# A change to a kernel

A Trainium2 kernel in raw Bass. Each change is traced through the code before it is run; then its result is given, and at the end why.

## The inputs

From the reference program:

~~~python
kernel_name = 'mk_xattn_seq_d2_seqx_r8_bc8aa5'
~~~

The reference program's inputs, by name, type and shape:

~~~text
x: float32 [8, 256, 128]
ctx_1024: float32 [8, 256, 128]
mask_Bx1x1xS2_if1: int32 [8, 1, 1, 256]
mask_Bx1xSxS2_if1: int32 [8, 1, 256, 256]
L0_xattn_Wq: float32 [128, 128]
L0_xattn_bq: float32 [128]
L0_xattn_Wk: float32 [128, 128]
L0_xattn_bk: float32 [128]
L0_xattn_Wv: float32 [128, 128]
L0_xattn_bv: float32 [128]
L0_xattn_Wo: float32 [128, 128]
L0_xattn_bo: float32 [128]
L0_xattn_ln1_g: float32 [128]
L0_xattn_ln1_b: float32 [128]
L0_xattn_W1: float32 [128, 512]
L0_xattn_b1: float32 [512]
L0_xattn_W2: float32 [512, 128]
L0_xattn_b2: float32 [128]
L0_xattn_ln2_g: float32 [128]
L0_xattn_ln2_b: float32 [128]
L1_xattn_sa_wq: float32 [128, 128]
L1_xattn_sa_bq: float32 [128]
L1_xattn_sa_wk: float32 [128, 128]
L1_xattn_sa_bk: float32 [128]
L1_xattn_sa_wv: float32 [128, 128]
L1_xattn_sa_bv: float32 [128]
L1_xattn_sa_wo: float32 [128, 128]
L1_xattn_sa_bo: float32 [128]
L1_xattn_ca_wq: float32 [128, 128]
L1_xattn_ca_bq: float32 [128]
L1_xattn_ca_wk: float32 [128, 128]
L1_xattn_ca_bk: float32 [128]
L1_xattn_ca_wv: float32 [128, 128]
L1_xattn_ca_bv: float32 [128]
L1_xattn_ca_wo: float32 [128, 128]
L1_xattn_ca_bo: float32 [128]
L1_xattn_ffn_w1: float32 [512, 128]
L1_xattn_ffn_b1: float32 [512]
L1_xattn_ffn_w2: float32 [128, 512]
L1_xattn_ffn_b2: float32 [128]
L1_xattn_ln1_g: float32 [128]
L1_xattn_ln1_b: float32 [128]
L1_xattn_ln2_g: float32 [128]
L1_xattn_ln2_b: float32 [128]
L1_xattn_ln3_g: float32 [128]
L1_xattn_ln3_b: float32 [128]
~~~

## The kernel

This version passes the check below. Parts that the changes do not touch are left out, as marked.

~~~python
import numpy as np
import concourse.bass as bass
from concourse import mybir
from contextlib import ExitStack
f32 = mybir.dt.float32
bf16 = mybir.dt.bfloat16
i32 = mybir.dt.int32
ALU = mybir.AluOpType
ACT = mybir.ActivationFunctionType
AX = mybir.AxisListType
BATCHES, TOKENS, D = 8, 256, 128
HEADS, DK, FF = 16, 8, 512
P = 128
TILES = TOKENS // P
CHUNKS = FF // P
PAIRS = HEADS // 2
LAYERS = 3
CAUSAL, SELF, CROSS = range(LAYERS)
EPS = 1e-5
BIG = float(2 ** 100)
SCALE = float(1 / np.sqrt(np.float32(DK)))
Q_PARTS = [0, 0, 0, 1, 1, 2]
K_PARTS = [0, 1, 2, 0, 1, 0]
TERMS = len(Q_PARTS)
MAX_ROW = 1 + TERMS * DK
ROWS_S = MAX_ROW
ROWS_T = MAX_ROW + 3
VW = DK + 1
VCOLS = HEADS * VW + 16
LOOP_FROM, LOOP_TO = 3, 7
STEPS = 16
UNITS = [12, 16, 16]
BQ, BK, BO = 0, 3, 6
B2, B1 = 9, 11
NCOL = B1 + 2 * CHUNKS
BV, LNG, LNB = 0, 3, 8
NROW = 13
LN_OUT = {CAUSAL: 0, SELF: 2, CROSS: 3}
LN_TAIL = {CAUSAL: 1, CROSS: 4}
FFN = {CAUSAL: 0, CROSS: 1}
class Batch:
    def __init__(self, reg, off):
        self.reg, self.off = reg, off
# ... lines 44 to 47 left out
def exists(b):
    return isinstance(b, Batch) or 0 <= b < BATCHES
def value(b, per=1, plus=0):
    if isinstance(b, Batch):
        return b.reg * per + (b.off * per + plus)
    return b * per + plus
class Signals:
    def __init__(self, sem, names, by=1):
        self.sem, self.names, self.by = sem, list(names), by
    def upto(self, b, name):
        n = len(self.names)
        return self.sem, value(b, n * self.by, (self.names.index(name) + 1) * self.by)
# ... lines 60 to 64 left out
def units(l, g, step):
    n = UNITS[l] // 2
    at = step - 8 * g
    return [u + g * n for u in range(n) if at == u * 8 // n] if 0 <= at < 8 else []
# ... lines 69 to 75 left out
def attention_program(nc, x, ctx, key_mask, self_mask, w4, w1, w2, bias_col, bias_row, out, mask_rows):
    es = ExitStack()
    with es:
        def sb(name, shape, dt=f32):
            return es.enter_context(nc.sbuf_tensor(name, shape, dt))
        def sem(name):
            return es.enter_context(nc.semaphore(name))
        def signals(name, names, by=1):
            return Signals(sem(name), names, by)
        def per_layer(name, names, by=1):
            return [signals(f"{name}{l}", names(l) if callable(names) else names, by) for l in range(LAYERS)]
# ... lines 87 to 98 left out
        eps = sb("eps", [P, TILES])
        km_int = sb("km_int", [BATCHES, TOKENS], i32)
        km_bias = sb("km_bias", [BATCHES, TOKENS], bf16)
        q_stack = [sb(f"q_stack{l}", [ROWS_T, HEADS, TOKENS], bf16) for l in range(LAYERS)]
        k_stack = [sb(f"k_stack{l}", [ROWS_T, HEADS, TOKENS], bf16) for l in range(LAYERS)]
        v_sb = [sb(f"v_sb{l}", [P, TILES, VCOLS]) for l in range(LAYERS)]
        neg_max = [sb(f"neg_max{l}", [P, TILES, HEADS]) for l in range(LAYERS)]
        max_rest = [sb(f"max_rest{l}", [P, TILES, HEADS]) for l in range(LAYERS)]
# ... lines 107 to 115 left out
        mean_var = [sb(f"mean_var{l}", [P, TILES, 2]) for l in range(LAYERS)]
        var_eps = [sb(f"var_eps{l}", [P, TILES]) for l in range(LAYERS)]
        rstd = [sb(f"rstd{l}", [P, TILES]) for l in range(LAYERS)]
        centred = [sb(f"centred{l}", [P, TILES, D]) for l in range(LAYERS)]
        x1 = [sb(f"x1_{l}", [P, TILES, D]) for l in range(LAYERS)]
        x2 = [sb(f"x2_{l}", [P, TILES, D]) for l in range(LAYERS)]
# ... lines 122 to 133 left out
        in_t = [sb(f"in_t{l}", [P, 2, TOKENS]) for l in range(LAYERS)]
        qk = [sb(f"qk{l}", [P, 2 * TOKENS]) for l in range(LAYERS)]
        qk_rest = [sb(f"qk_rest{l}", [P, 2 * TOKENS]) for l in range(LAYERS)]
        qk_part = [sb(f"qk_part{l}", [P, 3, 2 * TOKENS], bf16) for l in range(LAYERS)]
        sm_int = sb("sm_int", [P, TILES, TOKENS], i32)
        sm_q = sb("sm_q", [P, TILES, TOKENS], bf16)
        sm_k = sb("sm_k", [P, TILES, TOKENS], bf16)
        p_sb = sb("p_sb", [P, TILES, HEADS, TOKENS])
        bank = [es.enter_context(nc.psum_tensor(f"bank{n}", [P, 512], f32)) for n in range(8)]
        S_BANK, T_BANK = bank[0:2], bank[2:4]
        O_BANK, M_BANK, OUT_BANK, TAIL_BANK = bank[4:8]
        loaded = [sem(f"loaded{n}") for n in range(6)]
        consts = signals("consts", ["memsets", "selects", "mask"])
        made = sem("made")
        mask_saved = sem("mask_saved")
        x_loaded = sem("x_loaded")
        ctx_loaded = {CAUSAL: sem("ctx_loaded0"), CROSS: sem("ctx_loaded2")}
        resid_loaded = sem("resid_loaded")
        sm_loaded = sem("sm_loaded")
        out_stored = sem("out_stored")
        stacked = [sem(f"stacked{l}") for l in range(LAYERS)]
        STACKED = [2 * TERMS * 16, 2 * TERMS * 16, (2 * TERMS + 1) * 16]
        s_written = per_layer("s_written", lambda l: range(UNITS[l]))
        s_read = per_layer("s_read", lambda l: range(UNITS[l]))
        t_written = per_layer("t_written", lambda l: range(UNITS[l]))
# ... lines 159 to 167 left out
        out_dve = per_layer("out_dve", lambda l: ["recip0"] + ["keep0"] * (l == CAUSAL) + [
            "norm0", "recip1", "norm1", "add", "stats", "aggr", "centre0", "centre1", "norm_a", "norm_b"])
        out_pool = per_layer("out_pool", ["eps", "pow"])
        tail_pe = per_layer("tail_pe", ["x", "up0", "up1", "down", "back"])
        tail_act = per_layer("tail_act", ["x", "up0", "up1", "down"])
        tail_dve = per_layer("tail_dve", ["add", "stats", "aggr", "centre0", "centre1", "norm_a", "norm_b"])
        tail_pool = per_layer("tail_pool", ["eps", "pow"])
        prep_pe = per_layer("prep_pe", lambda l: ["in", "qk", "v"] + ["mask"] * (l == SELF))
        prep_act = per_layer("prep_act", lambda l: ["in", "qk"] + ["mask"] * (l == SELF))
        prep_dve = per_layer("prep_dve", ["v", "part1", "part2"])
        prep_pool = per_layer("prep_pool", ["rest", "part3"])
        mask_q = signals("mask_q", ["bias"])
        resid_kept = {SELF: signals("resid_kept1", ["copy"]), CROSS: signals("resid_kept2", ["copy"])}
        def iterations(eng, slot):
            for i in range(-1, LOOP_FROM):
                for s in range(3):
                    slot(i, s)
            with eng.Fori(LOOP_FROM, LOOP_TO) as reg:
                for s in range(3):
                    slot(Batch(reg, 0), s)
            for i in range(LOOP_TO, BATCHES + LAYERS):
                for s in range(3):
                    slot(i, s)
        def earlier_slot(i, s):
            while True:
                i, s = (i, s - 1) if s else (i - 1, 2)
                if isinstance(i, Batch):
# ... lines 195 to 201 left out
        def _(sp):
# ... lines 203 to 205 left out
            def tokens(a, b):
                at = bass.ds(value(b), 1) if isinstance(b, Batch) else slice(b, b + 1)
                return a[at, :, :].rearrange("a (t p) d -> (a p) t d", p=P)
            def load_prepare0(b):
                if isinstance(b, Batch) or b > 0:
                    sp.wait_ge(*prep_pe[CAUSAL].upto(b - 1, "in"))
                sp.dma_start(x_in[:], tokens(x, b)).then_inc(x_loaded, 16)
                sp.dma_start(ctx_in[CAUSAL][:], tokens(ctx, b)).then_inc(ctx_loaded[CAUSAL], 16)
            def stack(l, b):
                for part, of in (("part1", prep_dve), ("part2", prep_dve), ("part3", prep_pool)):
                    sp.wait_ge(*of[l].upto(b, part))
                    n = int(part[-1]) - 1
                    if n == 0 and l == CROSS:
                        at = bass.ds(value(b), 1) if isinstance(b, Batch) else slice(b, b + 1)
                        sp.dma_start(k_stack[l][0:1, :, :],
                                     mask_rows[at, :].rearrange("(a h) k -> a h k", a=1)
                                     .broadcast_to([1, HEADS, TOKENS])).then_inc(stacked[l], 16)
                    for st, parts, c in ((q_stack, Q_PARTS, 0), (k_stack, K_PARTS, 1)):
                        for t in range(TERMS):
                            if parts[t] == n:
                                sp.dma_start(st[l][1 + DK * t:1 + DK * (t + 1), :, :],
                                             qk_part[l][:, n, c * TOKENS:(c + 1) * TOKENS])\
                                    .then_inc(stacked[l], 16)
            def max_dma(l, b, g):
                sp.wait_ge(*max_copied[l].upto(b, g))
                sp.dma_start(q_stack[l][MAX_ROW:MAX_ROW + 3, 8 * g:8 * g + 8, :],
                             max_rows[l][:, g, :]).then_inc(max_in[l][g].sem, 16)
            def slot(i, s):
                (l, b), (ln, bn), (lo, bo), (lt, bt) = slot_tasks(i, s)
                first = not isinstance(i, Batch) and i == -1
                if s == 0 and exists(i + 1) and not first:
                    load_prepare0(i + 1)
                if s == 0 and exists(i):
                    sp.dma_start(resid[CAUSAL][:], tokens(x, i)).then_inc(resid_loaded, 16)
                if s == 1 and exists(i):
                    at = bass.ds(value(i), 1) if isinstance(i, Batch) else slice(i, i + 1)
                    sp.dma_start(sm_int[:], self_mask[at, :, :].rearrange("a (t p) k -> (a p) t k", p=P))\
                        .then_inc(sm_loaded, 16)
                if s == 2 and exists(i - 1):
                    if isinstance(i, Batch) or i > 1:
                        sp.wait_ge(*prep_pe[CROSS].upto(i - 2, "in"))
                    sp.dma_start(ctx_in[CROSS][:], tokens(ctx, i - 1)).then_inc(ctx_loaded[CROSS], 16)
                if exists(b):
                    max_dma(l, b, 1)
                if s == 1 and exists(bt):
                    sp.wait_ge(*tail_dve[CROSS].upto(bt, "norm_b"))
                    sp.dma_start(tokens(out, bt), x2[CROSS][:]).then_inc(out_stored, 16)
                if s == 0 and exists(bt):
                    stack(CROSS, bt)
                if exists(bn):
                    max_dma(ln, bn, 0)
                if s == 1 and exists(i + 1):
                    stack(CAUSAL, i + 1)
                if s == 2 and exists(bt):
                    stack(SELF, bt)
            sp.dma_start(km_int[:], key_mask).then_inc(loaded[5], 16)
# ... lines 262 to 271 left out
        def _(pe):
# ... lines 273 to 275 left out
                    pe.wait_ge(*last_read[name][0].upto(*last_read[name][1:]))
            def scores(l, b, u):
                if u == 0:
                    pe.wait_ge(stacked[l], value(b, STACKED[l], STACKED[l]))
                    if l == SELF:
                        pe.wait_ge(*mask_q.upto(b, "bias"))
                if u >= 2:
                    pe.wait_ge(*s_read[l].upto(b, u - 2))
# ... lines 284 to 374 left out
            def out_heads(l, b):
                bank_free("out")
                two_turns(OUT_BANK, lambda t: heads[l][:, t, :]).then_inc(out_pe[l].sem, 1)
                last_read["out"] = (out_act[l], b, "heads")
            def out_wo(l, b):
                bank_free("out")
                nc.tensor.matmul(OUT_BANK[:, 0:TOKENS], w4_sb[:, 4 * l + 3, :], heads_t[l][:],
                                 start=True, stop=True).then_inc(out_pe[l].sem, 1)
                last_read["out"] = (out_act[l], b, "wo")
            def out_back(l, b):
                bank_free("out")
                two_turns(OUT_BANK, lambda t: y_t[l][:, t * P:(t + 1) * P]).then_inc(out_pe[l].sem, 1)
                last_read["out"] = (out_dve[l], b, "add")
            def tail_x(l, b):
                bank_free("tail")
                pe.wait_ge(*out_dve[l].upto(b, "norm_b"))
                two_turns(TAIL_BANK, lambda t: x1[l][:, t, :]).then_inc(tail_pe[l].sem, 1)
                last_read["tail"] = (tail_act[l], b, "x")
            def tail_up(l, b, n):
                bank_free("tail")
                for c in range(2):
                    mm = nc.tensor.matmul(TAIL_BANK[:, c * TOKENS:(c + 1) * TOKENS],
                                          w1_sb[:, FFN[l], (2 * n + c) * P:(2 * n + c + 1) * P], x1_t[l][:],
                                          start=True, stop=True)
                mm.then_inc(tail_pe[l].sem, 1)
                last_read["tail"] = (tail_act[l], b, f"up{n}")
            def tail_down(l, b):
                bank_free("tail")
                for c in range(CHUNKS):
                    mm = nc.tensor.matmul(TAIL_BANK[:, 0:TOKENS], w2_sb[:, FFN[l], c, :], hid_t[l][:, c, :],
                                          start=(c == 0), stop=(c == CHUNKS - 1))
                mm.then_inc(tail_pe[l].sem, 1)
                last_read["tail"] = (tail_act[l], b, "down")
            def tail_back(l, b):
                bank_free("tail")
                two_turns(TAIL_BANK, lambda t: z_t[l][:, t * P:(t + 1) * P]).then_inc(tail_pe[l].sem, 1)
                last_read["tail"] = (tail_dve[l], b, "add")
            def prep_in(l, b):
                bank_free("tail")
                if l == CAUSAL:
                    pe.wait_ge(x_loaded, value(b, 16, 16))
                    src = x_in
                elif l == SELF:
                    pe.wait_ge(*tail_dve[CAUSAL].upto(b, "norm_b"))
                    src = x2[CAUSAL]
                else:
                    pe.wait_ge(*out_dve[SELF].upto(b, "norm_b"))
                    src = x1[SELF]
                mm = two_turns(TAIL_BANK, lambda t: src[:, t, :])
                if l != SELF:
                    pe.wait_ge(ctx_loaded[l], value(b, 16, 16))
                    mm = two_turns(TAIL_BANK[:, TOKENS:2 * TOKENS], lambda t: ctx_in[l][:, t, :])
                mm.then_inc(prep_pe[l].sem, 1)
                last_read["tail"] = (prep_act[l], b, "in")
            def prep_qk(l, b):
                bank_free("tail")
                for c in range(2):
                    mm = nc.tensor.matmul(TAIL_BANK[:, c * TOKENS:(c + 1) * TOKENS], w4_sb[:, 4 * l + c, :],
                                          in_t[l][:, 0 if l == SELF else c, :], start=True, stop=True)
                mm.then_inc(prep_pe[l].sem, 1)
                last_read["tail"] = (prep_act[l], b, "qk")
            def prep_v(l, b):
                bank_free("tail")
                kv = 0 if l == SELF else 1
                for kt in range(TILES):
                    mm = nc.tensor.matmul(TAIL_BANK[:, kt * D:(kt + 1) * D], in_t[l][:, kv, kt * P:(kt + 1) * P],
                                          w4_sb[:, 4 * l + 2, :], start=True, stop=True)
                mm.then_inc(prep_pe[l].sem, 1)
                last_read["tail"] = (prep_dve[l], b, "v")
            def prep_mask(b):
                bank_free("tail")
                pe.wait_ge(*mask_q.upto(b, "bias"))
                for kt in range(TILES):
                    for qt in range(TILES):
                        mm = nc.tensor.transpose(
                            TAIL_BANK[:, :].bitcast(bf16)[:, kt * TOKENS + qt * P:kt * TOKENS + (qt + 1) * P],
                            sm_q[:, qt, kt * P:(kt + 1) * P], ident_b[:])
                mm.then_inc(prep_pe[SELF].sem, 1)
                last_read["tail"] = (prep_act[SELF], b, "mask")
            def slot(i, s):
                (l, b), (ln, bn), (lo, bo), (lt, bt) = slot_tasks(i, s)
                for t in range(STEPS):
# ... lines 457 to 478 left out
                            out_wo(lo, bo)
                        if t == 11:
                            out_back(lo, bo)
                    if exists(bt) and lt in FFN:
                        if t == 0:
                            tail_x(lt, bt)
                        if t == 1:
                            tail_up(lt, bt, 0)
                        if t == 3:
                            tail_up(lt, bt, 1)
                        if t == 5:
                            tail_down(lt, bt)
                        if t == 6:
                            tail_back(lt, bt)
                    if exists(bt) and lt == CAUSAL:
                        if t == 11:
                            prep_in(SELF, bt)
                        if t == 12:
                            prep_qk(SELF, bt)
                        if t == 13:
                            prep_v(SELF, bt)
                        if t == 14:
                            prep_mask(bt)
                    if exists(bt) and lt == SELF:
                        if t == 1:
                            prep_in(CROSS, bt)
                        if t == 3:
                            prep_qk(CROSS, bt)
                        if t == 5:
                            prep_v(CROSS, bt)
                    if s == 1 and exists(i + 1):
                        if t == 8:
                            prep_in(CAUSAL, i + 1)
                        if t == 10:
                            prep_qk(CAUSAL, i + 1)
                        if t == 12:
                            prep_v(CAUSAL, i + 1)
            for n in range(5):
                if n != 4:
                    pe.wait_ge(loaded[n], 16)
# ... lines 519 to 538 left out
        def _(act):
# ... lines 540 to 558 left out
            def out_heads(l, b):
                act.wait_ge(*out_pe[l].upto(b, "heads"))
                nc.scalar.activation(heads_t[l][:], OUT_BANK[:, 0:TOKENS], ACT.Copy).then_inc(out_act[l].sem, 1)
            def out_wo(l, b):
                act.wait_ge(*out_pe[l].upto(b, "wo"))
                nc.scalar.activation(y_t[l][:], OUT_BANK[:, 0:TOKENS], ACT.Identity,
                                     bias=col[:, BO + l:BO + l + 1]).then_inc(out_act[l].sem, 1)
            def tail_x(l, b):
                act.wait_ge(*tail_pe[l].upto(b, "x"))
                nc.scalar.activation(x1_t[l][:], TAIL_BANK[:, 0:TOKENS], ACT.Copy).then_inc(tail_act[l].sem, 1)
            def tail_up(l, b, n):
                act.wait_ge(*tail_pe[l].upto(b, f"up{n}"))
                for c in range(2):
                    at = B1 + FFN[l] * CHUNKS + 2 * n + c
                    ins = nc.scalar.activation(hid_t[l][:, 2 * n + c, :], TAIL_BANK[:, c * TOKENS:(c + 1) * TOKENS],
                                               ACT.Relu, bias=col[:, at:at + 1])
                ins.then_inc(tail_act[l].sem, 1)
            def tail_down(l, b):
                act.wait_ge(*tail_pe[l].upto(b, "down"))
                nc.scalar.activation(z_t[l][:], TAIL_BANK[:, 0:TOKENS], ACT.Identity,
                                     bias=col[:, B2 + FFN[l]:B2 + FFN[l] + 1]).then_inc(tail_act[l].sem, 1)
            def prep_in(l, b):
                act.wait_ge(*prep_pe[l].upto(b, "in"))
                n = 1 if l == SELF else 2
                nc.scalar.activation(in_t[l][:, 0:n, :].rearrange("p a t -> p (a t)"), TAIL_BANK[:, 0:n * TOKENS],
                                     ACT.Copy).then_inc(prep_act[l].sem, 1)
            def prep_qk(l, b):
                act.wait_ge(*prep_pe[l].upto(b, "qk"))
                for c, at in ((0, BQ + l), (1, BK + l)):
                    ins = nc.scalar.activation(qk[l][:, c * TOKENS:(c + 1) * TOKENS],
                                               TAIL_BANK[:, c * TOKENS:(c + 1) * TOKENS], ACT.Identity,
                                               bias=col[:, at:at + 1])
                ins.then_inc(prep_act[l].sem, 1)
            def prep_mask(b):
                act.wait_ge(*prep_pe[SELF].upto(b, "mask"))
                nc.scalar.activation(sm_k[:, :, :].rearrange("p t q -> p (t q)"),
                                     TAIL_BANK[:, :].bitcast(bf16)[:, 0:2 * TOKENS], ACT.Copy)\
                    .then_inc(prep_act[SELF].sem, 1)
            def slot(i, s):
                (l, b), (ln, bn), (lo, bo), (lt, bt) = slot_tasks(i, s)
                for t in range(STEPS + 1):
                    if t == 3 and exists(b):
                        copy_max(l, b, 1)
                    if exists(b):
                        for u in [*units(l, 0, t), *units(l, 1, t)]:
                            exps(l, b, u, i, s)
                    if t == 2 and exists(bo):
                        copy_o(lo, bo, 1)
                    if t == 11 and exists(b):
                        copy_o(l, b, 0)
                    if t == 11 and exists(bn):
                        copy_max(ln, bn, 0)
                    if exists(bo):
                        if t == 8:
                            out_heads(lo, bo)
                        if t == 10:
                            out_wo(lo, bo)
                    if exists(bt) and lt in FFN:
                        if t == 0:
                            tail_x(lt, bt)
                        if t == 2:
                            tail_up(lt, bt, 0)
                        if t == 4:
                            tail_up(lt, bt, 1)
                        if t == 5:
                            tail_down(lt, bt)
                    if exists(bt) and lt == CAUSAL:
                        if t == 11:
                            prep_in(SELF, bt)
                        if t == 12:
                            prep_qk(SELF, bt)
                        if t == 14:
                            prep_mask(bt)
                    if exists(bt) and lt == SELF:
                        if t == 2:
                            prep_in(CROSS, bt)
                        if t == 4:
                            prep_qk(CROSS, bt)
                    if s == 1 and exists(i + 1):
                        if t == 9:
                            prep_in(CAUSAL, i + 1)
                        if t == 11:
                            prep_qk(CAUSAL, i + 1)
            act.wait_ge(loaded[3], 16)
            iterations(act, slot)
        @block.vector
        def _(dve):
# ... lines 646 to 710 left out
            def out_ln_end(l, b):
                if l == SELF and (isinstance(b, Batch) or b > 0):
                    dve.wait_ge(*resid_kept[CROSS].upto(b - 1, "copy"))
                layer_norm_end(l, b, out_dve[l], out_pool, rstd, centred, LN_OUT[l], x1)
            def tail_ln(l, b):
                dve.wait_ge(*tail_pe[l].upto(b, "back"))
                layer_norm(l, b, tail_dve[l], tail_pool, TAIL_BANK, x1[l], z, tstats, tmean_var, trstd, tcentred,
                           LN_TAIL[l], x2)
            def tail_ln_end(l, b):
                if l == CROSS and (isinstance(b, Batch) or b > 0):
                    dve.wait_ge(out_stored, value(b, 16))
                if l == CAUSAL and (isinstance(b, Batch) or b > 0):
                    dve.wait_ge(*resid_kept[SELF].upto(b - 1, "copy"))
                layer_norm_end(l, b, tail_dve[l], tail_pool, trstd, tcentred, LN_TAIL[l], x2)
            def prep_v(l, b):
                dve.wait_ge(*prep_pe[l].upto(b, "v"))
                nc.vector.tensor_tensor(
                    v_sb[l][:, :, 0:HEADS * VW].rearrange("p t (h w) -> p t h w", w=VW)[:, :, :, 0:DK],
                    TAIL_BANK[:, 0:TILES * D].rearrange("p (t h d) -> p t h d", t=TILES, d=DK),
                    row[:, BV + l:BV + l + 1, :].rearrange("p a (h d) -> p a h d", d=DK)
                    .broadcast_to([P, TILES, HEADS, DK]), ALU.add).then_inc(prep_dve[l].sem, 1)
            def prep_part1(l, b):
                if isinstance(b, Batch) or b > 0:
                    dve.wait_ge(*t_written[l].upto(b - 1, UNITS[l] - 1))
                    dve.wait_ge(stacked[l], value(b, STACKED[l]))
                dve.wait_ge(*prep_act[l].upto(b, "qk"))
                nc.vector.tensor_copy(qk_part[l][:, 0, :], qk[l][:]).then_inc(prep_dve[l].sem, 1)
            def prep_part2(l, b):
                dve.wait_ge(*prep_pool[l].upto(b, "rest"))
                nc.vector.tensor_copy(qk_part[l][:, 1, :], qk_rest[l][:]).then_inc(prep_dve[l].sem, 1)
            def keep_residual(l, b, src, src_done):
                if isinstance(b, Batch) or b > 0:
                    dve.wait_ge(*out_dve[l].upto(b - 1, "add"))
# ... lines 744 to 753 left out
            def slot(i, s):
                (l, b), (ln, bn), (lo, bo), (lt, bt) = slot_tasks(i, s)
                for t in range(STEPS + 1):
                    if t == 2 and s == 0 and exists(i - 1):
                        keep_residual(SELF, i - 1, x2[CAUSAL], tail_dve[CAUSAL])
                    if t == 2 and s == 1 and exists(i - 2):
                        keep_residual(CROSS, i - 2, x1[SELF], out_dve[SELF])
                    if t == 3 and s == 2 and exists(i):
                        mask_bias(i)
                    if t == 1 and exists(b):
                        split_max(l, b, 1)
                    if exists(bn):
                        for u in [*units(ln, 0, t), *units(ln, 1, t)]:
                            reduce_unit(ln, bn, u)
                    if t == 8 and exists(bn):
                        split_max(ln, bn, 0)
                    if exists(bo):
                        if t == 4:
                            out_norm(lo, bo, 0)
                        if t == 6:
                            out_norm(lo, bo, 1)
                        if t == 12:
                            out_ln(lo, bo)
                        if t == 14:
                            out_ln_end(lo, bo)
                    if exists(bt) and lt in FFN:
                        if t == 7:
                            tail_ln(lt, bt)
                        if t == 9:
                            tail_ln_end(lt, bt)
                    if exists(bt) and lt == CAUSAL:
                        if t == 13:
                            prep_v(SELF, bt)
                            prep_part1(SELF, bt)
                        if t == 16:
                            prep_part2(SELF, bt)
                    if exists(bt) and lt == SELF:
                        if t == 5:
                            prep_v(CROSS, bt)
                            prep_part1(CROSS, bt)
                        if t == 8:
                            prep_part2(CROSS, bt)
                    if s == 1 and exists(i + 1):
                        if t == 12:
                            prep_v(CAUSAL, i + 1)
                            prep_part1(CAUSAL, i + 1)
                        if t == 15:
                            prep_part2(CAUSAL, i + 1)
            dve.wait_ge(loaded[4], 16)
            dve.wait_ge(*consts.upto(0, "selects"))
            iterations(dve, slot)
        @block.gpsimd
        def _(pool):
# ... lines 807 to 810 left out
            nc.gpsimd.memset(keep_row[:], 1.0).then_inc(made, 1)
            nc.gpsimd.memset(half_neg[:], -0.5).then_inc(made, 1)
            nc.gpsimd.memset(eps[:], EPS).then_inc(made, 1)
            for l in range(LAYERS):
                nc.gpsimd.memset(v_sb[l][:], 1.0).then_inc(made, 1)
                nc.gpsimd.memset(q_stack[l][:], 1.0).then_inc(made, 1)
                nc.gpsimd.memset(k_stack[l][:], 1.0).then_inc(made, 1)
            pool.wait_ge(made, 7 + 3 * LAYERS)
            for l in range(LAYERS):
                nc.gpsimd.memset(k_stack[l][0:1, :, :], 0.0).then_inc(made, 1)
            pool.wait_ge(made, 7 + 4 * LAYERS)
            nc.gpsimd.memset(var_eps[0][:], 0.0).then_inc(consts.sem, 1)
            for m in (ident_f, ident_b):
                nc.gpsimd.affine_select(out=m[:], in_=m[:], compare_op=ALU.not_equal, fill=1.0, base=0,
                                        pattern=[[-1, P]], channel_multiplier=1).then_inc(made, 1)
            nc.gpsimd.affine_select(out=causal_q[:], in_=causal_q[:], compare_op=ALU.is_gt, fill=-BIG, base=0,
                                    pattern=[[-1, P]], channel_multiplier=1).then_inc(made, 1)
            nc.gpsimd.affine_select(out=causal_k[:], in_=causal_k[:], compare_op=ALU.is_gt, fill=-BIG, base=0,
                                    pattern=[[1, P]], channel_multiplier=-1).then_inc(made, 1)
            pool.wait_ge(made, 11 + 4 * LAYERS)
            nc.gpsimd.affine_select(out=keep_row[:], in_=keep_row[:], compare_op=ALU.is_gt, fill=0.0, base=0,
                                    pattern=[[0, 1]], channel_multiplier=1).then_inc(consts.sem, 1)
            pool.wait_ge(loaded[5], 16)
            nc.gpsimd.tensor_scalar(km_bias[:], km_int[:], 0.0, -BIG, ALU.is_equal, ALU.mult)\
                .then_inc(consts.sem, 1)
            def rstd_of(l, b, dve, done, mv, ve, rs):
                pool.wait_ge(*dve[l].upto(b, "aggr"))
                nc.gpsimd.tensor_tensor(ve[l][:], mv[l][:, :, 1], eps[:], ALU.add).then_inc(done[l].sem, 1)
                pool.wait_ge(*done[l].upto(b, "eps"))
                nc.gpsimd.tensor_tensor(rs[l][:], ve[l][:], half_neg[:], ALU.pow).then_inc(done[l].sem, 1)
            def prep_rest(l, b):
                pool.wait_ge(*prep_dve[l].upto(b, "part1"))
                nc.gpsimd.tensor_tensor(qk_rest[l][:], qk[l][:], qk_part[l][:, 0, :], ALU.subtract)\
                    .then_inc(prep_pool[l].sem, 1)
            def prep_part3(l, b):
                pool.wait_ge(*prep_dve[l].upto(b, "part2"))
                nc.gpsimd.tensor_tensor(qk_part[l][:, 2, :], qk_rest[l][:], qk_part[l][:, 1, :], ALU.subtract)\
                    .then_inc(prep_pool[l].sem, 1)
            def slot(i, s):
                (l, b), (ln, bn), (lo, bo), (lt, bt) = slot_tasks(i, s)
                if exists(bt) and lt == SELF:
                    prep_rest(CROSS, bt)
                    prep_part3(CROSS, bt)
                if exists(bt) and lt in FFN:
                    rstd_of(lt, bt, tail_dve, tail_pool, tmean_var, tvar_eps, trstd)
                if s == 2 and exists(bt):
                    prep_rest(SELF, bt)
                if s == 1 and exists(i + 1):
                    prep_rest(CAUSAL, i + 1)
                if exists(bo):
                    rstd_of(lo, bo, out_dve, out_pool, mean_var, var_eps, rstd)
                if s == 1 and exists(i + 1):
                    prep_part3(CAUSAL, i + 1)
                if s == 2 and exists(bt):
                    prep_part3(SELF, bt)
            iterations(pool, slot)
def kernel(**inputs):
    import concourse.bacc as bacc
    from concourse.bass_utils import run_bass_kernel_spmd
# ... lines 870 to 879 left out
    rows = [a[L0 + "bv"], a[L1 + "sa_bv"], a[L1 + "ca_bv"],
            a[L0 + "ln1_g"], a[L0 + "ln2_g"], a[L1 + "ln1_g"], a[L1 + "ln2_g"], a[L1 + "ln3_g"],
            a[L0 + "ln1_b"], a[L0 + "ln2_b"], a[L1 + "ln1_b"], a[L1 + "ln2_b"], a[L1 + "ln3_b"]]
# ... lines 883 to 892 left out
    args = [nc.dram_tensor(k, v.shape, mybir.dt.from_np(v.dtype), kind="ExternalInput").ap()
            for k, v in arrays.items()]
    out = nc.dram_tensor("out", (BATCHES, TOKENS, D), f32, kind="ExternalOutput").ap()
    mask_rows = nc.dram_tensor("mask_rows", (BATCHES, TOKENS), bf16, kind="Internal").ap()
# ... lines 897 to 900 left out
~~~

## The check

Each version is built for the chip and then run in the instruction-level simulator with its race detector on. The run must end, and the outputs must be finite and agree with the reference within bounds. A version can fail by a data race, a semaphore race, a deadlock, NaN or inf, wrong values, a read of memory that it has not written, or a refusal by the build. The simulator fills memory that was never written with NaN and refuses most reads of bytes that still belong to an earlier tile.

## Change 1, to the kernel above

~~~diff
--- before.py
+++ after.py
@@ -19,9 +19,8 @@
 EPS = 1e-5
 BIG = float(2 ** 100)
 SCALE = float(1 / np.sqrt(np.float32(DK)))
-Q_PARTS = [0, 0, 0, 1, 1, 2]
-K_PARTS = [0, 1, 2, 0, 1, 0]
-TERMS = len(Q_PARTS)
+PRODUCTS = [(0, 0), (0, 1), (1, 0), (1, 1), (0, 2), (2, 0)]
+TERMS = len(PRODUCTS)
 MAX_ROW = 1 + TERMS * DK
 ROWS_S = MAX_ROW
 ROWS_T = MAX_ROW + 3
@@ -99,8 +98,9 @@
         eps = sb("eps", [P, TILES])
         km_int = sb("km_int", [BATCHES, TOKENS], i32)
         km_bias = sb("km_bias", [BATCHES, TOKENS], bf16)
-        q_stack = [sb(f"q_stack{l}", [ROWS_T, HEADS, TOKENS], bf16) for l in range(LAYERS)]
-        k_stack = [sb(f"k_stack{l}", [ROWS_T, HEADS, TOKENS], bf16) for l in range(LAYERS)]
+        stacks = [sb(f"stacks{l}", [ROWS_T, HEADS, 2, TOKENS], bf16) for l in range(LAYERS)]
+        q_stack = [st[:, :, 0, :] for st in stacks]
+        k_stack = [st[:, :, 1, :] for st in stacks]
         v_sb = [sb(f"v_sb{l}", [P, TILES, VCOLS]) for l in range(LAYERS)]
         neg_max = [sb(f"neg_max{l}", [P, TILES, HEADS]) for l in range(LAYERS)]
         max_rest = [sb(f"max_rest{l}", [P, TILES, HEADS]) for l in range(LAYERS)]
@@ -134,7 +134,7 @@
         in_t = [sb(f"in_t{l}", [P, 2, TOKENS]) for l in range(LAYERS)]
         qk = [sb(f"qk{l}", [P, 2 * TOKENS]) for l in range(LAYERS)]
         qk_rest = [sb(f"qk_rest{l}", [P, 2 * TOKENS]) for l in range(LAYERS)]
-        qk_part = [sb(f"qk_part{l}", [P, 3, 2 * TOKENS], bf16) for l in range(LAYERS)]
+        qk_part = [sb(f"qk_part{l}", [P, 2, 3, TOKENS], bf16) for l in range(LAYERS)]
         sm_int = sb("sm_int", [P, TILES, TOKENS], i32)
         sm_q = sb("sm_q", [P, TILES, TOKENS], bf16)
         sm_k = sb("sm_k", [P, TILES, TOKENS], bf16)
@@ -143,7 +143,8 @@
         S_BANK, T_BANK = bank[0:2], bank[2:4]
         O_BANK, M_BANK, OUT_BANK, TAIL_BANK = bank[4:8]
         loaded = [sem(f"loaded{n}") for n in range(6)]
-        consts = signals("consts", ["memsets", "selects", "mask"])
+        consts = signals("consts", ["selects", "mask"])
+        stacks_set = [sem(f"stacks_set{l}") for l in range(LAYERS)]
         made = sem("made")
         mask_saved = sem("mask_saved")
         x_loaded = sem("x_loaded")
@@ -152,7 +153,7 @@
         sm_loaded = sem("sm_loaded")
         out_stored = sem("out_stored")
         stacked = [sem(f"stacked{l}") for l in range(LAYERS)]
-        STACKED = [2 * TERMS * 16, 2 * TERMS * 16, (2 * TERMS + 1) * 16]
+        STACKED = [TERMS * 16, TERMS * 16, (TERMS + 1) * 16]
         s_written = per_layer("s_written", lambda l: range(UNITS[l]))
         s_read = per_layer("s_read", lambda l: range(UNITS[l]))
         t_written = per_layer("t_written", lambda l: range(UNITS[l]))
@@ -172,9 +173,9 @@
         tail_act = per_layer("tail_act", ["x", "up0", "up1", "down"])
         tail_dve = per_layer("tail_dve", ["add", "stats", "aggr", "centre0", "centre1", "norm_a", "norm_b"])
         tail_pool = per_layer("tail_pool", ["eps", "pow"])
-        prep_pe = per_layer("prep_pe", lambda l: ["in", "qk", "v"] + ["mask"] * (l == SELF))
-        prep_act = per_layer("prep_act", lambda l: ["in", "qk"] + ["mask"] * (l == SELF))
-        prep_dve = per_layer("prep_dve", ["v", "part1", "part2"])
+        prep_pe = per_layer("prep_pe", lambda l: ["mask"] * (l == SELF) + ["in", "qk", "v"])
+        prep_act = per_layer("prep_act", lambda l: ["mask"] * (l == SELF) + ["in", "qk"])
+        prep_dve = per_layer("prep_dve", ["part1", "v", "part2"])
         prep_pool = per_layer("prep_pool", ["rest", "part3"])
         mask_q = signals("mask_q", ["bias"])
         resid_kept = {SELF: signals("resid_kept1", ["copy"]), CROSS: signals("resid_kept2", ["copy"])}
@@ -188,6 +189,17 @@
             for i in range(LOOP_TO, BATCHES + LAYERS):
                 for s in range(3):
                     slot(i, s)
+        def constant_rows(eng, l):
+            for n, (rows, is_) in enumerate(((v_sb[l][:], 1.0), (k_stack[l][32:ROWS_T], 1.0),
+                                             (q_stack[l][0:1], 1.0), (k_stack[l][0:1], 0.0))):
+                if n and eng is nc.gpsimd:
+                    eng.wait_ge(stacks_set[l], n)
+                eng.memset(rows, is_).then_inc(stacks_set[l], 1)
+        SET = 4
+        def starts(b):
+            return not isinstance(b, Batch) and b == 0
+        def halves(a):
+            return a[:, :].rearrange("p (c t) -> p c t", c=2)
         def earlier_slot(i, s):
             while True:
                 i, s = (i, s - 1) if s else (i - 1, 2)
@@ -212,6 +224,8 @@
                 sp.dma_start(x_in[:], tokens(x, b)).then_inc(x_loaded, 16)
                 sp.dma_start(ctx_in[CAUSAL][:], tokens(ctx, b)).then_inc(ctx_loaded[CAUSAL], 16)
             def stack(l, b):
+                if starts(b):
+                    sp.wait_ge(stacks_set[l], SET)
                 for part, of in (("part1", prep_dve), ("part2", prep_dve), ("part3", prep_pool)):
                     sp.wait_ge(*of[l].upto(b, part))
                     n = int(part[-1]) - 1
@@ -220,12 +234,11 @@
                         sp.dma_start(k_stack[l][0:1, :, :],
                                      mask_rows[at, :].rearrange("(a h) k -> a h k", a=1)
                                      .broadcast_to([1, HEADS, TOKENS])).then_inc(stacked[l], 16)
-                    for st, parts, c in ((q_stack, Q_PARTS, 0), (k_stack, K_PARTS, 1)):
-                        for t in range(TERMS):
-                            if parts[t] == n:
-                                sp.dma_start(st[l][1 + DK * t:1 + DK * (t + 1), :, :],
-                                             qk_part[l][:, n, c * TOKENS:(c + 1) * TOKENS])\
-                                    .then_inc(stacked[l], 16)
+                    for t, (qn, kn) in enumerate(PRODUCTS):
+                        if max(qn, kn) == n:
+                            flat = qk_part[l][:, :, :, :].rearrange("p c n t -> p (c n) t")
+                            sp.dma_start(stacks[l][1 + DK * t:1 + DK * (t + 1), :, :, :],
+                                         flat[:, qn:3 + kn + 1:3 + kn - qn, :]).then_inc(stacked[l], 16)
             def max_dma(l, b, g):
                 sp.wait_ge(*max_copied[l].upto(b, g))
                 sp.dma_start(q_stack[l][MAX_ROW:MAX_ROW + 3, 8 * g:8 * g + 8, :],
@@ -247,15 +260,15 @@
                     sp.dma_start(ctx_in[CROSS][:], tokens(ctx, i - 1)).then_inc(ctx_loaded[CROSS], 16)
                 if exists(b):
                     max_dma(l, b, 1)
-                if s == 1 and exists(bt):
-                    sp.wait_ge(*tail_dve[CROSS].upto(bt, "norm_b"))
-                    sp.dma_start(tokens(out, bt), x2[CROSS][:]).then_inc(out_stored, 16)
+                if s == 1 and exists(i + 1):
+                    stack(CAUSAL, i + 1)
                 if s == 0 and exists(bt):
                     stack(CROSS, bt)
                 if exists(bn):
                     max_dma(ln, bn, 0)
-                if s == 1 and exists(i + 1):
-                    stack(CAUSAL, i + 1)
+                if s == 1 and exists(bt):
+                    sp.wait_ge(*tail_dve[CROSS].upto(bt, "norm_b"))
+                    sp.dma_start(tokens(out, bt), x2[CROSS][:]).then_inc(out_stored, 16)
                 if s == 2 and exists(bt):
                     stack(SELF, bt)
             sp.dma_start(km_int[:], key_mask).then_inc(loaded[5], 16)
@@ -276,6 +289,8 @@
                     pe.wait_ge(*last_read[name][0].upto(*last_read[name][1:]))
             def scores(l, b, u):
                 if u == 0:
+                    if starts(b):
+                        pe.wait_ge(stacks_set[l], SET)
                     pe.wait_ge(stacked[l], value(b, STACKED[l], STACKED[l]))
                     if l == SELF:
                         pe.wait_ge(*mask_q.upto(b, "bias"))
@@ -479,26 +494,36 @@
                             out_wo(lo, bo)
                         if t == 11:
                             out_back(lo, bo)
-                    if exists(bt) and lt in FFN:
+                    if exists(bt) and lt == CROSS:
+                        if t == 1:
+                            tail_x(lt, bt)
+                        if t == 4:
+                            tail_up(lt, bt, 0)
+                        if t == 6:
+                            tail_up(lt, bt, 1)
+                        if t == 8:
+                            tail_down(lt, bt)
+                        if t == 10:
+                            tail_back(lt, bt)
+                    if exists(bt) and lt == CAUSAL:
                         if t == 0:
                             tail_x(lt, bt)
                         if t == 1:
                             tail_up(lt, bt, 0)
+                        if t == 2:
+                            tail_up(lt, bt, 1)
                         if t == 3:
-                            tail_up(lt, bt, 1)
-                        if t == 5:
                             tail_down(lt, bt)
+                        if t == 4:
+                            tail_back(lt, bt)
                         if t == 6:
-                            tail_back(lt, bt)
-                    if exists(bt) and lt == CAUSAL:
+                            prep_mask(bt)
+                        if t == 8:
+                            prep_in(SELF, bt)
+                        if t == 9:
+                            prep_qk(SELF, bt)
                         if t == 11:
-                            prep_in(SELF, bt)
-                        if t == 12:
-                            prep_qk(SELF, bt)
-                        if t == 13:
                             prep_v(SELF, bt)
-                        if t == 14:
-                            prep_mask(bt)
                     if exists(bt) and lt == SELF:
                         if t == 1:
                             prep_in(CROSS, bt)
@@ -506,13 +531,13 @@
                             prep_qk(CROSS, bt)
                         if t == 5:
                             prep_v(CROSS, bt)
-                    if s == 1 and exists(i + 1):
+                    if s == 0 and exists(i + 1):
                         if t == 8:
                             prep_in(CAUSAL, i + 1)
-                        if t == 10:
+                        if t == 11:
                             prep_qk(CAUSAL, i + 1)
-                        if t == 12:
-                            prep_v(CAUSAL, i + 1)
+                    if s == 1 and exists(i + 1) and t == 2:
+                        prep_v(CAUSAL, i + 1)
             for n in range(5):
                 if n != 4:
                     pe.wait_ge(loaded[n], 16)
@@ -613,31 +638,39 @@
                             out_heads(lo, bo)
                         if t == 10:
                             out_wo(lo, bo)
-                    if exists(bt) and lt in FFN:
+                    if exists(bt) and lt == CROSS:
+                        if t == 1:
+                            tail_x(lt, bt)
+                        if t == 5:
+                            tail_up(lt, bt, 0)
+                        if t == 7:
+                            tail_up(lt, bt, 1)
+                        if t == 8:
+                            tail_down(lt, bt)
+                    if exists(bt) and lt == CAUSAL:
                         if t == 0:
                             tail_x(lt, bt)
+                        if t == 1:
+                            tail_up(lt, bt, 0)
                         if t == 2:
-                            tail_up(lt, bt, 0)
-                        if t == 4:
                             tail_up(lt, bt, 1)
-                        if t == 5:
+                        if t == 3:
                             tail_down(lt, bt)
-                    if exists(bt) and lt == CAUSAL:
-                        if t == 11:
+                        if t == 6:
+                            prep_mask(bt)
+                        if t == 8:
                             prep_in(SELF, bt)
-                        if t == 12:
+                        if t == 9:
                             prep_qk(SELF, bt)
-                        if t == 14:
-                            prep_mask(bt)
                     if exists(bt) and lt == SELF:
                         if t == 2:
                             prep_in(CROSS, bt)
                         if t == 4:
                             prep_qk(CROSS, bt)
-                    if s == 1 and exists(i + 1):
+                    if s == 0 and exists(i + 1):
                         if t == 9:
                             prep_in(CAUSAL, i + 1)
-                        if t == 11:
+                        if t == 12:
                             prep_qk(CAUSAL, i + 1)
             act.wait_ge(loaded[3], 16)
             iterations(act, slot)
@@ -723,6 +756,8 @@
                     dve.wait_ge(*resid_kept[SELF].upto(b - 1, "copy"))
                 layer_norm_end(l, b, tail_dve[l], tail_pool, trstd, tcentred, LN_TAIL[l], x2)
             def prep_v(l, b):
+                if starts(b):
+                    dve.wait_ge(stacks_set[l], SET)
                 dve.wait_ge(*prep_pe[l].upto(b, "v"))
                 nc.vector.tensor_tensor(
                     v_sb[l][:, :, 0:HEADS * VW].rearrange("p t (h w) -> p t h w", w=VW)[:, :, :, 0:DK],
@@ -734,10 +769,10 @@
                     dve.wait_ge(*t_written[l].upto(b - 1, UNITS[l] - 1))
                     dve.wait_ge(stacked[l], value(b, STACKED[l]))
                 dve.wait_ge(*prep_act[l].upto(b, "qk"))
-                nc.vector.tensor_copy(qk_part[l][:, 0, :], qk[l][:]).then_inc(prep_dve[l].sem, 1)
+                nc.vector.tensor_copy(qk_part[l][:, :, 0, :], halves(qk[l])).then_inc(prep_dve[l].sem, 1)
             def prep_part2(l, b):
                 dve.wait_ge(*prep_pool[l].upto(b, "rest"))
-                nc.vector.tensor_copy(qk_part[l][:, 1, :], qk_rest[l][:]).then_inc(prep_dve[l].sem, 1)
+                nc.vector.tensor_copy(qk_part[l][:, :, 1, :], halves(qk_rest[l])).then_inc(prep_dve[l].sem, 1)
             def keep_residual(l, b, src, src_done):
                 if isinstance(b, Batch) or b > 0:
                     dve.wait_ge(*out_dve[l].upto(b - 1, "add"))
@@ -762,6 +797,8 @@
                         mask_bias(i)
                     if t == 1 and exists(b):
                         split_max(l, b, 1)
+                    if t == 0 and s == 1 and exists(i + 1):
+                        prep_part1(CAUSAL, i + 1)
                     if exists(bn):
                         for u in [*units(ln, 0, t), *units(ln, 1, t)]:
                             reduce_unit(ln, bn, u)
@@ -776,29 +813,32 @@
                             out_ln(lo, bo)
                         if t == 14:
                             out_ln_end(lo, bo)
-                    if exists(bt) and lt in FFN:
-                        if t == 7:
+                    if exists(bt) and lt == CROSS:
+                        if t == 10:
                             tail_ln(lt, bt)
-                        if t == 9:
+                        if t == 12:
                             tail_ln_end(lt, bt)
                     if exists(bt) and lt == CAUSAL:
-                        if t == 13:
+                        if t == 5:
+                            tail_ln(lt, bt)
+                        if t == 7:
+                            tail_ln_end(lt, bt)
+                        if t == 10:
+                            prep_part1(SELF, bt)
+                        if t == 11:
                             prep_v(SELF, bt)
-                            prep_part1(SELF, bt)
-                        if t == 16:
+                        if t == 12:
                             prep_part2(SELF, bt)
                     if exists(bt) and lt == SELF:
                         if t == 5:
+                            prep_part1(CROSS, bt)
                             prep_v(CROSS, bt)
-                            prep_part1(CROSS, bt)
                         if t == 8:
                             prep_part2(CROSS, bt)
-                    if s == 1 and exists(i + 1):
-                        if t == 12:
-                            prep_v(CAUSAL, i + 1)
-                            prep_part1(CAUSAL, i + 1)
-                        if t == 15:
-                            prep_part2(CAUSAL, i + 1)
+                    if s == 1 and exists(i + 1) and t == 3:
+                        prep_v(CAUSAL, i + 1)
+                        prep_part2(CAUSAL, i + 1)
+            constant_rows(nc.vector, CAUSAL)
             dve.wait_ge(loaded[4], 16)
             dve.wait_ge(*consts.upto(0, "selects"))
             iterations(dve, slot)
@@ -811,15 +851,7 @@
             nc.gpsimd.memset(keep_row[:], 1.0).then_inc(made, 1)
             nc.gpsimd.memset(half_neg[:], -0.5).then_inc(made, 1)
             nc.gpsimd.memset(eps[:], EPS).then_inc(made, 1)
-            for l in range(LAYERS):
-                nc.gpsimd.memset(v_sb[l][:], 1.0).then_inc(made, 1)
-                nc.gpsimd.memset(q_stack[l][:], 1.0).then_inc(made, 1)
-                nc.gpsimd.memset(k_stack[l][:], 1.0).then_inc(made, 1)
-            pool.wait_ge(made, 7 + 3 * LAYERS)
-            for l in range(LAYERS):
-                nc.gpsimd.memset(k_stack[l][0:1, :, :], 0.0).then_inc(made, 1)
-            pool.wait_ge(made, 7 + 4 * LAYERS)
-            nc.gpsimd.memset(var_eps[0][:], 0.0).then_inc(consts.sem, 1)
+            pool.wait_ge(made, 7)
             for m in (ident_f, ident_b):
                 nc.gpsimd.affine_select(out=m[:], in_=m[:], compare_op=ALU.not_equal, fill=1.0, base=0,
                                         pattern=[[-1, P]], channel_multiplier=1).then_inc(made, 1)
@@ -827,12 +859,16 @@
                                     pattern=[[-1, P]], channel_multiplier=1).then_inc(made, 1)
             nc.gpsimd.affine_select(out=causal_k[:], in_=causal_k[:], compare_op=ALU.is_gt, fill=-BIG, base=0,
                                     pattern=[[1, P]], channel_multiplier=-1).then_inc(made, 1)
-            pool.wait_ge(made, 11 + 4 * LAYERS)
+            pool.wait_ge(made, 11)
             nc.gpsimd.affine_select(out=keep_row[:], in_=keep_row[:], compare_op=ALU.is_gt, fill=0.0, base=0,
                                     pattern=[[0, 1]], channel_multiplier=1).then_inc(consts.sem, 1)
             pool.wait_ge(loaded[5], 16)
             nc.gpsimd.tensor_scalar(km_bias[:], km_int[:], 0.0, -BIG, ALU.is_equal, ALU.mult)\
                 .then_inc(consts.sem, 1)
+            pool.wait_ge(*consts.upto(0, "mask"))
+            constant_rows(nc.gpsimd, SELF)
+            pool.wait_ge(stacks_set[SELF], SET)
+            constant_rows(nc.gpsimd, CROSS)
             def rstd_of(l, b, dve, done, mv, ve, rs):
                 pool.wait_ge(*dve[l].upto(b, "aggr"))
                 nc.gpsimd.tensor_tensor(ve[l][:], mv[l][:, :, 1], eps[:], ALU.add).then_inc(done[l].sem, 1)
@@ -840,29 +876,30 @@
                 nc.gpsimd.tensor_tensor(rs[l][:], ve[l][:], half_neg[:], ALU.pow).then_inc(done[l].sem, 1)
             def prep_rest(l, b):
                 pool.wait_ge(*prep_dve[l].upto(b, "part1"))
-                nc.gpsimd.tensor_tensor(qk_rest[l][:], qk[l][:], qk_part[l][:, 0, :], ALU.subtract)\
+                nc.gpsimd.tensor_tensor(halves(qk_rest[l]), halves(qk[l]), qk_part[l][:, :, 0, :], ALU.subtract)\
                     .then_inc(prep_pool[l].sem, 1)
             def prep_part3(l, b):
                 pool.wait_ge(*prep_dve[l].upto(b, "part2"))
-                nc.gpsimd.tensor_tensor(qk_part[l][:, 2, :], qk_rest[l][:], qk_part[l][:, 1, :], ALU.subtract)\
+                nc.gpsimd.tensor_tensor(qk_part[l][:, :, 2, :], halves(qk_rest[l]), qk_part[l][:, :, 1, :], ALU.subtract)\
                     .then_inc(prep_pool[l].sem, 1)
             def slot(i, s):
                 (l, b), (ln, bn), (lo, bo), (lt, bt) = slot_tasks(i, s)
+                if s == 1 and exists(i + 1):
+                    prep_rest(CAUSAL, i + 1)
+                    prep_part3(CAUSAL, i + 1)
                 if exists(bt) and lt == SELF:
                     prep_rest(CROSS, bt)
                     prep_part3(CROSS, bt)
                 if exists(bt) and lt in FFN:
                     rstd_of(lt, bt, tail_dve, tail_pool, tmean_var, tvar_eps, trstd)
-                if s == 2 and exists(bt):
+                if exists(bt) and lt == CAUSAL:
                     prep_rest(SELF, bt)
-                if s == 1 and exists(i + 1):
-                    prep_rest(CAUSAL, i + 1)
-                if exists(bo):
+                if exists(bo) and not (exists(bt) and lt == CAUSAL):
                     rstd_of(lo, bo, out_dve, out_pool, mean_var, var_eps, rstd)
-                if s == 1 and exists(i + 1):
-                    prep_part3(CAUSAL, i + 1)
-                if s == 2 and exists(bt):
+                if exists(bt) and lt == CAUSAL:
                     prep_part3(SELF, bt)
+                    if exists(bo):
+                        rstd_of(lo, bo, out_dve, out_pool, mean_var, var_eps, rstd)
             iterations(pool, slot)
 def kernel(**inputs):
     import concourse.bacc as bacc
~~~

### Trace

1. Hunks in order.
 - `PRODUCTS` replaces `Q_PARTS` and `K_PARTS`.
 - `stacks[l]` of `[52, 16, 2, 256]` replaces two tensors; `q_stack` and `k_stack` become views of it.
 - `qk_part` becomes `[P, 2, 3, TOKENS]`.
 - `consts` loses "memsets"; `stacks_set` is new.
 - In `STACKED`, `2 * TERMS` becomes `TERMS`.
 - `prep_pe`, `prep_act` and `prep_dve` names are reordered.
 - Helpers `constant_rows`, `SET`, `starts` and `halves` are added.
 - `stack` issues one DMA per product; in sp the store and `stack(CAUSAL)` swap places.
 - `scores` and `prep_v` gain waits on `stacks_set`.
 - The tail and prep steps move on PE, ACT and DVE.
 - The pool's memsets, counts and order change.

2. Do the products and slices match? The old pairs are (0,0), (0,1), (0,2), (1,0), (1,1), (2,0); the new list holds the same six. In `flat`, the index is c*3+n. `flat[:, qn:3 + kn + 1:3 + kn - qn, :]` gives 0:4:3 → 0,3; 0:5:4 → 0,4; 1:4:2 → 1,3; 1:5:3 → 1,4; 0:6:5 → 0,5; 2:4:1 → 2,3. Each takes q part qn and k part kn.

3. Is the DMA element order right? The destination `[8, 16, 2, 256]` runs d, h, c, t; the source `[128, 2, 256]` runs p, c, t with p = 16d+h, as before with c added. Both sides hold 65,536 elements, and dim 0 alone steps partitions on both. The extra dimension must be accepted by the builder's DMA lowering; the printed lines do not settle that, nor does the Trainium skill give a dimension limit. It remains a residual risk.

4. Are the counts right? With max(qn, kn) = n, the groups have 1, 3 and 2 DMAs, so 6 × 16 = 96 = `TERMS * 16`; CROSS adds one mask-row DMA, 112. All DMAs of a batch share `stacked[l]`, and the Trainium skill's DMA page says intermediate values show nothing about what landed. Both waiters ask for full totals, and `prep_part1` waits for `value(b, STACKED[l])` before the next batch's parts exist, so two batches never mix increments.

5. Is every stack row written before a read? q row 0 is set to 1, k row 0 to 0, and k rows 32..51 to 1. ROWS_T = 52, so rows 49..51 of k are covered. Rows 1..48 of both come from the six DMAs; q rows 49..51 come from `max_dma`. `scores` uses are left out, but ROWS_S = 49 excludes the max rows. The k rows 32..48 are memset and later DMAed: `if starts(b): sp.wait_ge(stacks_set[l], SET)` orders that. PE makes the same wait.

6. Do the memsets race one another? On DVE there are no waits between the four, but they touch v_sb, k partitions 32..51, q partition 0 and k partition 0; these are disjoint bytes. On pool each waits for the preceding count. Only one engine increments each `stacks_set[l]`, and outside consumers want all 4. A start at partition 32 with 20 partitions stays within one quadrant.

7. Removed waits: `made` at 7+3L and 7+4L guarded only the removed memsets. Four hidden memsets plus three printed ones would make 7, then four selects make 11, consistent with `pool.wait_ge(made, 11)`. "selects" is now 1 and "mask" 2. The `var_eps[0]` memset's bytes are written by `rstd_of` before being read. A hidden use of "memsets" would fail at build, but no printed line has one.

8. Are the reordered names issued in that order? At s=2 PE issues mask t6, in t8, qk t9, v t11; ACT has 6, 8, 9; DVE has part1 t10, v t11, part2 t12. CAUSAL: part1 at (i,1) t0, v and part2 at t3. CROSS: part1 then v at t5, part2 at t8. All match. A stack completion still implies v, since part2 follows v.

9. Slot mapping is left out, but the printed calls are consistent with lt = SELF, CROSS, CAUSAL at s = 0, 1, 2. Does TAIL_BANK hand over properly? At (i,0): CROSS in/qk/v at t1, t3, t5, then CAUSAL in t8, qk t11. At (i,1): tail_x t1, CAUSAL prep_v t2, up0 t4, up1 t6, down t8, back t10. `tail_up` at t4 waits prep_dve "v" from DVE t3; ACT drains at t1, t5, t7, t8. At s=2 the readers follow at ACT t0..3, DVE t5, then ACT t6, t8, t9 and DVE t11. `bank_free` names the last reader each time. How that record crosses the loop edge is left out.

10. Can this cycle? At (i,1), DVE t0 part1 needs ACT qk from (i,0) t12 and the previous CAUSAL `t_written`, both earlier. Pool first does rest, then part3 waits for DVE t3 part2, which waits for that rest. DVE t3 prep_v needs PE t2, which needs ACT t1. Then CROSS rstd serves DVE t10/t12, and CAUSAL out rstd serves t12/t14. No cycle appears.

11. At s=2 pool runs tail rstd (DVE t5), rest SELF (t10), part3 (t12), then out rstd. DVE t12 does `out_ln` before `prep_part2`, and waits for pool's pow only at t14. When bt is absent the first `exists(bo)` branch runs instead, so it runs exactly once. Sp at (i,1) waits ACT t3, DVE t3 and pool part3, ACT t11, DVE t12: monotone.

12. Does ACT overwrite `qk[CAUSAL]` too early at (i,0) t12? Its readers for batch i are DVE part1 and pool rest; the DMAs counted in `stacked` follow both, PE's scores for batch i follow those, and ACT's exps at earlier steps follow PE. That is ordered, given the hidden exps wait on PE's units. `qk_part` is guarded by the `stacked` wait, and `qk_rest` by part1.

13. Can DVE overwrite `v_sb[CAUSAL]` while batch i's value matmuls run? PE's prep_v now comes at t2 of the next slot. ACT's `copy_o(lo, bo, 1)` at t2 suggests the last value matmuls come by then, before the printed prep_v in that slot. Matmuls complete in program order, so `prep_dve` v follows them. Their exact lines are left out; this is the thinnest margin.

14. Is `sm_k` overwritten early at s=2 t6? SELF's transposed scores run at s=1, so PE finishes them first; `prep_pe` mask orders ACT. Sm_q is ready at DVE t3 via `mask_q`. `x2[CAUSAL]` is written at t7, before PE's t8 read, by "norm_b".

15. Forecast: no fault is found in the printed lines. The riskiest new access is the DVE write of `v_sb[CAUSAL]` at t3, closed by `dve.wait_ge(*prep_pe[l].upto(b, "v"))` with PE order; next is the strided stacking DMA, closed by its index arithmetic. A pass is expected.

Verdict before the run: it passes the check (chance of passing: 77 in 100).

### Result

The version passed the check.

## Why change 1 passed

A near version failed with a data race:

~~~text
RaceCondition: Serialization hazard (Pool instruction with Q7 core 2 writing SBUF partitions 32-47 then Pool instruction with Q7 core 0 writing SBUF partitions 32-47): the earlier instruction is Pool instruction #19 and engine Pool is only synchronized with Pool instructions through #16 when the current instruction issues; two Q7 cores both reading, or both writing, the same 16 SBUF partitions at the same time can corrupt data and hang the Pool engine (seen on trn2 hardware). Make the Pool engine wait for the earlier instruction's completion before it issues the current one.
Earlier instruction:
[cut]
~~~

From that version to this one:

~~~diff
--- before.py
+++ after.py
@@ -191,8 +191,9 @@
                     slot(i, s)
         def constant_rows(eng, l):
-            eng.memset(v_sb[l][:], 1.0).then_inc(stacks_set[l], 1)
-            eng.memset(k_stack[l][32:ROWS_T], 1.0).then_inc(stacks_set[l], 1)
-            eng.memset(q_stack[l][0:1], 1.0).then_inc(stacks_set[l], 1)
-            eng.memset(k_stack[l][0:1], 0.0).then_inc(stacks_set[l], 1)
+            for n, (rows, is_) in enumerate(((v_sb[l][:], 1.0), (k_stack[l][32:ROWS_T], 1.0),
+                                             (q_stack[l][0:1], 1.0), (k_stack[l][0:1], 0.0))):
+                if n and eng is nc.gpsimd:
+                    eng.wait_ge(stacks_set[l], n)
+                eng.memset(rows, is_).then_inc(stacks_set[l], 1)
         SET = 4
         def starts(b):
@@ -865,6 +866,8 @@
             nc.gpsimd.tensor_scalar(km_bias[:], km_int[:], 0.0, -BIG, ALU.is_equal, ALU.mult)\
                 .then_inc(consts.sem, 1)
-            for l in (SELF, CROSS):
-                constant_rows(nc.gpsimd, l)
+            pool.wait_ge(*consts.upto(0, "mask"))
+            constant_rows(nc.gpsimd, SELF)
+            pool.wait_ge(stacks_set[SELF], SET)
+            constant_rows(nc.gpsimd, CROSS)
             def rstd_of(l, b, dve, done, mv, ve, rs):
                 pool.wait_ge(*dve[l].upto(b, "aggr"))
~~~

The easiest break is `constant_rows` on the Pool queue. `v_sb[l][:]` starts at partition 0, so core 2 writes partitions 32-47. `k_stack[l][32:ROWS_T]` starts at 32; with cores counted from the operand's start, core 0 writes the same partitions. The buffers differ, but the message's rule forbids two Q7 cores both writing the same 16 partitions at once, and the GPSIMD page says consecutive Pool instructions are no barrier between cores.

The near version issued the four memsets back to back. Its message fits that pair: core 2 writing, then core 0, with Pool instruction #19 unfinished as far as Pool had synchronized (through #16). #19 is likely a `v_sb` memset; the layer is not printed.

`eng.wait_ge(stacks_set[l], n)` closes it: n = 1 holds the offset memset until `v_sb` is done, n = 2 holds the next until the offset one is done. Before the change the printed Pool memsets all started at partition 0, so each core kept its partitions. On DVE no Q7 cores take part, and the four writes touch disjoint bytes. The added waits on "mask" and on `SET` separate instructions that start at partition 0, so they appear not to be what cured this pair; neither was run without the other edits.

The trace in hindsight. Right outcome. Step 6 quoted the deciding fact, that on Pool each memset "waits for the preceding count", but tested byte overlap and the quadrant, never the cores behind a start at partition 32; step 15 therefore named other accesses as the riskiest.

Step 7 is false where the removed waits "guarded only the removed memsets": 7+3L = 16 also counted the seven memsets that remain, and the selects edit five of those buffers in place. `pool.wait_ge(made, 7)` keeps that protection.

The pass settles step 3's doubt for the builder and step 13's margin for the simulator; neither is settled for a chip. Steps 9, 12 and 13 leaned on left-out lines, and 13 on a guess from `copy_o`. The other counts hold: 96, 112, 65,536 and 52.

To carry over. When Pool memsets of whole tiles are split into ones starting at other partitions, map each operand's Q7 cores from its own start partition and look for a completion wait between any two in which different cores write the same 16 partitions, even when the buffers differ.
